# A change to a kernel

A Trainium2 kernel in raw Bass. Each change is traced through the code before it is run; then its result is given, and at the end why.

## The inputs

From the reference program:

~~~python
kernel_name = 'mk_seq_postln_d1_jaxref_r4_5f08f1'
~~~

The reference program's inputs, by name, type and shape:

~~~text
L0_attn_x: float32 [2, 2048, 256]
L0_attn_w_in: float32 [256, 1288]
L0_attn_conv_w: float32 [768, 4]
L0_attn_conv_b: float32 [768]
L0_attn_dt_bias: float32 [8]
L0_attn_a_log: float32 [8]
L0_attn_d_skip: float32 [8]
L0_attn_norm_w: float32 [512]
L0_attn_w_out: float32 [512, 256]
L0_attn_w_fc: float32 [256, 1024]
L0_attn_w_proj: float32 [1024, 256]
L0_ffn_w1_w: float32 [1024, 256]
L0_ffn_w1_s: float32 [1024]
L0_ffn_w2_w: float32 [1024, 256]
L0_ffn_w2_s: float32 [1024]
L0_ffn_h1_w: float32 [1024, 1024]
L0_ffn_h1_s: float32 [1024]
L0_ffn_h2_w: float32 [1024, 1024]
L0_ffn_h2_s: float32 [1024]
L0_ffn_w3_w: float32 [256, 1024]
L0_ffn_w3_s: float32 [256]
~~~

## The kernel

This version passes the check below. Parts that the changes do not touch are left out, as marked.

~~~python
from contextlib import ExitStack
import concourse.bass as bass
from concourse import mybir
F32 = mybir.dt.float32
F32R = mybir.dt.float32r
I32 = mybir.dt.int32
BF16 = mybir.dt.bfloat16
ALU = mybir.AluOpType
ACT = mybir.ActivationFunctionType
AX = mybir.AxisListType
P = 128
TILE = 512
CH = TILE // P
D = 256
KD = D // P
INNER = 512
KI = INNER // P
HEADS = 8
HDIM = INNER // HEADS
CONV = INNER + 2 * P
MC = CONV // P
TAPS = 4
HALO = TAPS - 1
PROJ = 2 * INNER + 2 * P + HEADS
HID = 4 * D
KH = HID // P
# ... lines 27 to 31 left out
CONV_ORDER = (4, 0, 1, 2, 3, 5)
# ... lines 33 to 53 left out
HEAD = orders([f"xbc{m}" for m in CONV_ORDER] + [f"z{c}" for c in range(CH)], ["dtv"])
FIRST = orders(act_items(False, True), dve_items(True))
# ... lines 56 to 58 left out
ACT_BANKS, DVE_BANKS = 2, 3
# ... lines 60 to 66 left out
class Where:
# ... lines 68 to 71 left out
    def act(self, name):
        return self.base[0] + self.orders[0].index(name)
    def dve(self, name):
        return self.base[1] + self.orders[1].index(name)
    def hi(self, name):
# ... lines 77 to 81 left out
def ge(eng, s, value):
    if not (isinstance(value, int) and value <= 0):
        eng.wait_ge(s, value)
def post_ln_block(nc, x, x_t, w_in, conv_w, conv_b, dt_bias, a_log, d_skip, norm_w, w_out, w_fc, w_proj,
                  w_ffn, s1, s2, sh1, sh2, s3, out, seq_len):
    N = x.shape[0]
    TILES = N // TILE
    SEQ_TILES = seq_len // TILE
    PIECE = FFN_WORDS // TILES
    HALVES = 2
    PART = PIECE // HALVES
    LOW = PIECE // CHECKS
    assert PIECE * TILES == FFN_WORDS and LOW * CHECKS == PIECE and CHECKS == 2 * HALVES
    w_head, w_first = Where(HEAD, 0, ()), Where(FIRST, 0, (HEAD,))
# ... lines 96 to 99 left out
    with ctx:
        def sb(name, shape, dt=F32, into=ctx):
            return into.enter_context(nc.sbuf_tensor(name, shape, dt))
        def sem(name):
            return ctx.enter_context(nc.semaphore(name))
        class Steps:
            def __init__(self, eng, s, base):
                self.eng, self.s, self.base, self.n = eng, s, base, 0
            def mark(self, ins):
                self.n += 1
                ins.then_inc(self.s, 1)
                return self.n
            def wait(self, n):
                self.eng.wait_ge(self.s, self.base + n)
            def link(self, ins):
                self.wait(self.mark(ins))
        def layer_norm_stats(step, src, bn, mv, eps):
# ... lines 117 to 125 left out
            step.link(ts(mv[:, 1, :], mv[:, 1, :], 1.0 / D, eps, ALU.mult, ALU.add))
            return nc.vector.scalar_tensor_tensor(out=mv[:, 1, :], in0=mv[:, 2, :], scalar=0.25,
                                                  in1=mv[:, 1, :], op0=ALU.mult, op1=ALU.add)
        STAT_STEPS = CH + 6
        rows = lambda ap, at: (ap.rearrange("n f -> (n f)")[bass.ds(at, TILE * D)]
                               .rearrange("(c p f) -> p c f", p=P, f=D))
# ... lines 132 to 137 stand in the diff
        lowsum = sb("lowsum", [P, TILES * CHECKS])
        w_in_hi, w_in_lo = sb("w_in_hi", [P, KD, PROJ], F32R), sb("w_in_lo", [P, KD, PROJ], F32R)
        w1_sb, w2_sb = (w[:].rearrange("p k n -> p (k n)")[:, 0:KD * HID].rearrange("p (k n) -> p k n", k=KD)
                        for w in (w_in_hi, w_in_lo))
        x_in = sb("x_in", [P, CH, D])
# ... lines 143 to 148 stand in the diff
        s_wlo = sem("weight_lo_ready")
        s_nega = sem("neg_a_ready")
# ... lines 151 to 154 left out
        def load_ffn(sp, name, dst, s):
            at, k, n = FFN_COLS[name]
            sp.dma_start(dst[:].bitcast(F32), raw[:, at:at + k * n].rearrange("p (k n) -> p k n", k=k)).then_inc(s, 16)
        a_ctx = ctx.enter_context(ExitStack())
        A = lambda name, shape, dt=F32: sb(name, shape, dt, a_ctx)
# ... lines 160 to 166 left out
        w_fc_hi, w_fc_lo = A("w_fc_hi", [P, KD, HID], F32R), A("w_fc_lo", [P, KD, HID], F32R)
        w_pj_hi, w_pj_lo = A("w_pj_hi", [P, KH, D], F32R), A("w_pj_lo", [P, KH, D], F32R)
        conv_w_sb, conv_b_sb = A("conv_w_sb", [P, MC, TAPS]), A("conv_b_sb", [P, MC])
        dt_bias_b, neg_a, dskip_b = A("dt_bias_b", [P, HEADS]), A("neg_a", [P, HEADS]), A("dskip_b", [P, HEADS])
        norm_w_sb, a_log_b = A("norm_w_sb", [P, KI]), A("a_log_b", [P, HEADS])
        x_res = A("x_res", [P, CH, D])
        junk = A("junk", [P, INNER])
        xT = A("xT", [P, KD, TILE])
        x_rstd = A("x_rstd", [P, TILE])
        xnT_hi, xnT_lo = A("xnT_hi", [P, KD, TILE], F32R), A("xnT_lo", [P, KD, TILE], F32R)
        xp = A("xp", [P, MC, HALO + TILE])
        xc = A("xc", [P, MC, TILE])
        z_s = A("z_s", [P, CH, INNER])
        w_dt = A("w_dt", [P, KD, 2 * HEADS], F32R)
# ... lines 181 to 186 left out
        ssx, lnx, rsx, ssy, lny, rsy, ssh, lnh, r2h = (stat[:, i, :] for i in range(9))
        bn, mv, rsv = A("bn", [P, CH, 6]), A("mv", [P, 3, CH]), A("rsv", [P, CH])
        cum_l, cum_s = A("cum_l", [P, P], F32R), A("cum_s", [P, P], F32R)
        to_l, from_s = A("to_l", [P, HEADS, P], F32R), A("from_s", [P, CH, P], F32R)
        E = A("E", [P, 2, HEADS, P])
        GB = A("GB", [P, 2, 2 * P])
        xt, u, ud, y = (A(n, [P, 2, INNER]) for n in ("xt", "u", "ud", "y"))
        S = A("S", [P, 2, INNER])
        tmp = A("tmp", [P, INNER])
# ... lines 196 to 205 stand in the diff
        xh = chk_xh[:, PART:].rearrange("p (c n) -> p c n", c=CH)
        st_bank = banks[5]
# ... lines 208 to 215 stand in the diff
        s_xT = sem("xT_loaded")
        s_rsx = sem("x_rstd_ready")
        s_rsd = sem("x_rstd_stored")
        s_rsl = sem("x_rstd_spread")
        s_xn = sem("xn_ready")
        s_xnh = sem("xn_hi_ready")
        s_xnl = sem("xn_lo_ready")
# ... lines 223 to 227 left out
        s_ad = sem("act_item_drained")
        s_di = sem("dve_item_ready")
# ... lines 230 to 235 left out
        s_vdt = sem("dt_bias_step")
        s_wdt = sem("dt_weights_ready")
        s_cv = sem("conv_ready")
        s_xc = sem("xc_ready")
        s_halo = sem("halo_kept")
        s_start = sem("halo_and_state_cleared")
# ... lines 242 to 271 left out
        s_ds = sem("dve_step")
# ... lines 273 to 275 left out
        with nc.Block() as block:
            @block.sync
            def _(sp):
                def load_x(t, at):
                    ge(sp, s_rsx, t)
                    src = x.rearrange("n f -> (n f)")[bass.ds(at, TILE * D)].rearrange("(p c f) -> p c f", c=CH, f=D)
                    sp.dma_start(x_in[:], src).then_inc(s_x, 16)
                def load_xT(t, at):
                    ge(sp, s_xnl, t)
                    sp.dma_start(xT[:], x_t[:, bass.ds(at, TILE)].rearrange("(k p) n -> p k n", p=P)).then_inc(s_xT, 16)
                def spread_rstd(t):
# ... lines 287 to 293 stand in the diff
                    ge(sp, s_xh, t)
                    sp.dma_start(x_res[:], rows(x, at)).then_inc(s_xres, 16)
                def load_half(n, at):
                    ge(sp, s_sum, 2 * n)
                    sp.dma_start(chk, w_ffn[:, bass.ds(at, PART)]).then_inc(s_chk, 16)
                def copy_piece(at):
                    sp.dma_start(raw[:, bass.ds(at, PIECE)], w_ffn[:, bass.ds(at, PIECE)]).then_inc(s_raw, 16)
                def store_x1(t, at):
# ... lines 302 to 324 stand in the diff
                load_x(2, 2 * TILE * D)
                load_half(2, 2 * PART)
                def tile(i, at, at_x, at_xT, at_out, piece, half, next_half):
                    load_residual(i, at)
                    if at_xT is not None:
# ... lines 330 to 357 left out
                sp.wait_ge(s_rsx, TILES)
                sp.wait_ge(s_x1o, 16 * (TILES - 1) + 1)
                sp.dma_start(x_in[:], rows(x1_dram, 0)).then_inc(s_x1i, 16)
                store_x1(TILES - 1, (TILES - 1) * TILE * D)
            @block.tensor
            def _(pe):
# ... lines 364 to 375 left out
                def xbc(w, m):
                    b = act_item(w, f"xbc{m}")
                    cols = slice(INNER + m * P, INNER + (m + 1) * P)
                    for k in range(KD):
                        last = three(b[:], w_in_hi[:, k, cols], w_in_lo[:, k, cols],
                                     xnT_hi[:, k, :], xnT_lo[:, k, :], k == 0, k == KD - 1)
                    last.then_inc(s_ai, 1)
# ... lines 383 to 414 left out
                def exponents(w, i, c, n):
# ... lines 416 to 418 left out
                    src = to_l[:, n * 4:n * 4 + 4, :].rearrange("p h l -> p (h l)")
                    pe.matmul(b[:], from_s[:, c, :], src, start=True, stop=True).then_inc(s_di, 1)
                def sums(t):
                    pe.wait_ge(s_a, t + 1)
                    pe.wait_ge(s_sup, CH * t + 1)
                    pe.matmul(st_bank[:, 0:P], a4[:].rearrange("p r n -> p (r n)"), tri_mid[:], start=True, stop=True)
                    for n, tri in enumerate((tri_le, tri_gt)):
                        last = pe.matmul(st_bank[:, P + n * CH * HEADS:P + (n + 1) * CH * HEADS], tri[:], a, start=True,
                                         stop=True)
                    last.then_inc(s_cum, 1)
# ... lines 429 to 485 left out
                def iteration(w, i, mlp, more):
# ... lines 487 to 512 left out
                    if mlp:
                        fc(w, 5)
                    turn_x(w, i, 2)
                    if mlp:
                        proj(i - 1, 4)
# ... lines 518 to 523 stand in the diff
                        proj(i - 1, 5)
                    turn_y(w, i, 1)
# ... lines 526 to 528 left out
                    if mlp:
# ... lines 530 to 559 left out
                    if more:
                        sums(i + 1)
                        z_rows(w, 2)
                    turn_h(w, 0)
# ... lines 564 to 584 stand in the diff
                iteration(w_last, TILES - 1, True, False)
                proj(TILES - 1, 0)
# ... lines 587 to 592 left out
            def _(act):
                LOG_EXP = "natural_log_exp_and_others"
                act.sem_inc(s_ad, ACT_BANKS)
# ... lines 596 to 598 left out
                    act.wait_ge(s_ai, w.act(name) + 1)
                    return banks[w.act_bank(name)]
# ... lines 601 to 613 stand in the diff
                    nc.scalar.activation(flat3(xnT_hi), flat3(xT), ACT.Copy).then_inc(s_xnh, 1)
                def xbc(w, t, m):
                    b = item(w, f"xbc{m}")
                    if m == CONV_ORDER[0]:
                        ge(act, s_halo, t)
                    nc.scalar.activation(xp[:, m, HALO:], b[:], ACT.Copy)
                    nc.scalar.activation(xc[:, m, :], b[:], ACT.Copy,
                                         scale=conv_w_sb[:, m, TAPS - 1:TAPS]).then_inc(s_ad, 1)
                def softplus(step, w):
                    act.wait_ge(s_dd, w.dve("dtv") + 1 + DVE_BANKS)
                    step.link(nc.scalar.activation(ab_dt, v_dt, ACT.Abs))
                    step.link(nc.scalar.activation(e_dt, ab_dt, ACT.Exp, scale=-1.0))
                    nc.scalar.activation(ln_dt, e_dt, ACT.Ln, bias=eps[:, 2:3]).then_inc(s_dtl, 1)
                def z_silu(w, t, c):
                    b = item(w, f"z{c}")
                    if c == 0:
                        ge(act, s_y, CH * t)
                    nc.scalar.activation(z_s[:, c, :], b[:], ACT.Silu).then_inc(s_ad, 1)
                def conv_silu(t, n):
                    m = CONV_ORDER[n]
                    act.wait_ge(s_cv, MC * t + n + 1)
                    nc.scalar.activation(xc[:, m, :], xc[:, m, :], ACT.Silu,
                                         bias=conv_b_sb[:, m:m + 1]).then_inc(s_xc, 1)
                def rows(w, i, c):
                    b = item(w, f"xt{c}")
                    if c >= 2:
                        act.wait_ge(s_skip, CH * i + c - 1)
                    nc.scalar.activation(xt[:, c % 2, :], b[:], ACT.Copy).then_inc(s_ad, 1)
                def scores(w, i, c):
# ... lines 643 to 646 left out
                    nc.scalar.activation(GB[:, c % 2, :], b[:, 0:2 * P], ACT.Copy).then_inc(s_ad, 1)
# ... lines 648 to 669 left out
                def low_sum(i, n):
                    act.wait_ge(s_low, CHECKS * i + n + 1)
                    part = chk[:, n % HALVES * LOW:(n % HALVES + 1) * LOW]
                    nc.scalar.activation(part, part.bitcast(I32), ACT.Copy,
                                         accum_out=lowsum[:, bass.ds(CHECKS * i + n, 1)]).then_inc(s_sum, 1)
                def hT(w):
# ... lines 676 to 686 left out
                def fc(w, t, j):
# ... lines 688 to 690 left out
                    nc.scalar.activation(m_fc[:, j % 2, :], b[:], ACT.Relu).then_inc(s_ad, 1)
                def fc_square(w, t, j):
                    m = m_fc[:, j % 2, :]
                    act.wait_ge(s_ad, w.act(f"fc{j}") + 1 + ACT_BANKS)
                    nc.scalar.activation(m, m, ACT.Square).then_inc(s_m, 1)
                    if j >= MB:
# ... lines 697 to 702 stand in the diff
                    step = Steps(act, s_as, X_STEPS + DT_STEPS + per * i)
                    rows(w, i, 0)
                    if mlp:
                        fc_square(before, i - 1, 2)
                    scores(w, i, 0)
# ... lines 708 to 713 stand in the diff
                        x_rms(step, i + 1)
                    low_sum(i, 0)
                    if mlp:
                        fc(w, i - 1, 3)
                    rows(w, i, 1)
                    if mlp:
# ... lines 720 to 725 stand in the diff
                    low_sum(i, 1)
                    yT(w, 0)
                    if mlp:
                        fc(w, i - 1, 5)
                    rows(w, i, 2)
                    if mlp:
# ... lines 732 to 737 stand in the diff
                    if mlp:
                        fc(w, i - 1, 6)
                        fc_square(w, i - 1, 6)
                    yT(w, 1)
                    if mlp:
# ... lines 743 to 767 left out
                    if more:
                        z_silu(w, i + 1, 0)
                        conv_silu(i + 1, 0)
                        z_silu(w, i + 1, 1)
# ... lines 772 to 783 stand in the diff
                        conv_silu(i + 1, 4)
                    fc_square(w, i, 1)
                    fc(w, i, 2)
                    if more:
                        conv_silu(i + 1, 5)
                    assert step.n == (per if more else C_STEPS), step.n
# ... lines 790 to 820 stand in the diff
                with act.Fori(2, TILES - 1) as i:
                    iteration(w_loop(i), i, w_loop(i - 1), True)
# ... lines 823 to 829 left out
            def _(pool):
                pool.memset(ident[:], 0.0).then_inc(s_masks, 1)
                pool.memset(ones[:], 1.0).then_inc(s_masks, 1)
# ... lines 833 to 840 left out
                pool.affine_select(out=tri_gt[:], in_=ones[:], compare_op=ALU.is_gt, fill=0.0, base=0,
                                   pattern=[[-1, P]], channel_multiplier=1).then_inc(s_masks, 1)
                pool.affine_select(out=half, in_=ones[:], compare_op=ALU.is_ge, fill=0.0, base=P // 2 - 1,
                                   pattern=[[0, P]], channel_multiplier=-1).then_inc(s_masks, 1)
                pool.memset(rsv[:], 0.0).then_inc(s_masks, 1)
# ... lines 846 to 863 stand in the diff
                        to_l[:], cum_l[:].bitcast(F32).unsqueeze(1).broadcast_to([P, HEADS, P]),
                        own_head[:].unsqueeze(2).broadcast_to([P, HEADS, P]), ALU.mult).then_inc(s_dop, 1)
                    nc.gpsimd.tensor_tensor(
                        from_s[:], cum_s[:].bitcast(F32).unsqueeze(1).broadcast_to([P, CH, P]),
                        own_chunk[:].unsqueeze(2).broadcast_to([P, CH, P]), ALU.mult).then_inc(s_dop, 1)
# ... lines 869 to 872 left out
                def m_lo_part(t, j):
                    pool.wait_ge(s_mh, KH * t + j + 1)
                    nc.gpsimd.tensor_tensor(m_lo[:, j % MB, :], m_fc[:, j % 2, :], m_hi[:, j % MB, :].bitcast(F32),
                                            ALU.subtract).then_inc(s_ml, 1)
                def chunk_totals(i):
                    pool.wait_ge(s_dec, i + 1)
                    nc.gpsimd.tensor_tensor(dec[:, 2, :], dec[:, 0, :], dec[:, 1, :], ALU.mult).then_inc(s_tot, 1)
                def make_u(w, i, c):
                    pool.wait_ge(s_ad, w.act(f"xt{c}") + 1 + ACT_BANKS)
                    if c >= 2:
                        pool.wait_ge(s_si, CH * i + c - 1)
                    nc.gpsimd.tensor_tensor(heads(u[:, c % 2, :]), heads(xt[:, c % 2, :]),
                                            bc(dt[:, c * HEADS:(c + 1) * HEADS]), ALU.mult).then_inc(s_u, 1)
                def make_ud(w, i, c):
                    pool.wait_ge(s_u, CH * i + c + 1)
                    nc.gpsimd.tensor_tensor(heads(ud[:, c % 2, :]), heads(u[:, c % 2, :]),
                                            bc(dec[:, 1, c * HEADS:(c + 1) * HEADS]), ALU.mult).then_inc(s_ud, 1)
                def make_skip(w, i, c):
# ... lines 891 to 893 left out
                    nc.gpsimd.tensor_tensor(heads(y[:, c % 2, :]), heads(xt[:, c % 2, :]), bc(dskip_b[:]),
                                            ALU.mult).then_inc(s_skip, 1)
                def decay_state(i, c):
# ... lines 897 to 900 left out
                    nc.gpsimd.tensor_tensor(heads(S[:, o, :]), heads(S[:, b, :]),
                                            bc(dec[:, 2, c * HEADS:(c + 1) * HEADS]), ALU.mult).then_inc(s_sdec, 1)
                def iteration(w, i, mlp, more, norm):
                    make_u(w, i, 0)
# ... lines 905 to 916 stand in the diff
                    if norm:
                        x1_rstd(i - 2)
# ... lines 919 to 924 stand in the diff
                    make_u(w, i, 3)
                    make_ud(w, i, 3)
                    make_skip(w, i, 3)
                    decay_state(i, 3)
# ... lines 929 to 935 stand in the diff
                    iteration(w_loop(i), i, True, True, True)
# ... lines 937 to 942 left out
            def _(dve):
                dve.sem_inc(s_dd, DVE_BANKS)
                dve.sem_inc(s_sup, 1)
                dve.sem_inc(s_pjd, 1)
# ... lines 947 to 953 stand in the diff
                    dve.wait_ge(s_di, w.dve(name) + 1)
                    return banks[w.dve_bank(name)]
                def lo_part(w, name, hi, lo):
                    dve.wait_ge(s_hi, w.hi(name) + 1)
                    nc.vector.tensor_tensor(lo, banks[w.dve_bank(name)][:], hi.bitcast(F32),
# ... lines 959 to 965 stand in the diff
                    dve.wait_ge(s_xnh, t + 1)
                    nc.vector.tensor_tensor(flat3(xnT_lo), flat3(xT), flat3(xnT_hi).bitcast(F32),
                                            ALU.subtract).then_inc(s_xnl, 1)
                def tap(step, w, t, m, n):
                    if n == 0:
                        dve.wait_ge(s_ad, w.act(f"xbc{m}") + 1 + ACT_BANKS)
                    else:
                        step.wait(taps[m])
                    ins = nc.vector.scalar_tensor_tensor(out=xc[:, m, :], in0=xp[:, m, n:n + TILE],
                                                         scalar=conv_w_sb[:, m, n:n + 1], in1=xc[:, m, :],
                                                         op0=ALU.mult, op1=ALU.add)
                    if n == TAPS - 2:
                        ins.then_inc(s_cv, 1)
                    else:
                        taps[m] = step.mark(ins)
                def bias_dt(w, t):
                    b = item(w, "dtv")[:, 0:CH * 2 * HEADS].rearrange("p (c n) -> p c n", c=CH)
                    nc.vector.tensor_tensor(chunks(v_dt), b[:, :, HEADS:], per_chunk(dt_bias_b[:]),
                                            ALU.add).then_inc(s_vdt, 1)
                    dve.wait_ge(s_vdt, t + 1)
                    nc.vector.tensor_tensor(chunks(v_dt), b[:, :, 0:HEADS], chunks(v_dt), ALU.add).then_inc(s_dd, 1)
                def dt_and_a(step, t):
                    dve.wait_ge(s_dtl, t + 1)
                    step.link(nc.vector.tensor_scalar(c_dt, e_dt, 1.0, -1.0, ALU.add, ALU.add))
                    step.link(nc.vector.tensor_tensor(r_dt, e_dt, c_dt, ALU.subtract))
                    step.link(nc.vector.tensor_tensor(l_dt, ln_dt, r_dt, ALU.add))
                    step.link(nc.vector.scalar_tensor_tensor(out=dt, in0=v_dt, scalar=0.0, in1=l_dt,
                                                             op0=ALU.max, op1=ALU.add))
                    nc.vector.tensor_tensor(a4[:].rearrange("p r (c h) -> p r c h", c=CH),
                                            chunks(dt).unsqueeze(1).broadcast_to([P, 4, CH, HEADS]),
                                            neg_a[:].unsqueeze(1).unsqueeze(1).broadcast_to([P, 4, CH, HEADS]),
                                            ALU.mult).then_inc(s_a, 1)
                def sums_lo(t):
                    dve.wait_ge(s_chi, 2 * t + 2)
                    for n, dst in enumerate((cum_l, cum_s)):
                        r = slice(n * 64 + 32, n * 64 + 64)
                        nc.vector.tensor_tensor(dst[r, :], st_bank[r, 0:P], dst[r, :].bitcast(F32),
                                                ALU.subtract).then_inc(s_clo, 1)
# ... lines 1004 to 1032 left out
                def state(step, i, c):
# ... lines 1034 to 1036 left out
                    ins = nc.vector.tensor_tensor(o, o, st_bank[:], ALU.add)
# ... lines 1038 to 1049 left out
                def add_out(w, i, c):
# ... lines 1051 to 1055 left out
                    nc.vector.scalar_tensor_tensor(out=h[:, c, :], in0=b[:, 0:D], scalar=rsy[:, c:c + 1],
                                                   in1=x_res[:, c, :], op0=ALU.mult, op1=ALU.add).then_inc(s_dd, 1)
                def low_bits(i, n):
                    if n % HALVES == 0:
                        dve.wait_ge(s_chk, 32 * i + 16 * (n // HALVES) + 16)
                    part = chk[:, n % HALVES * LOW:(n % HALVES + 1) * LOW].bitcast(I32)
                    nc.vector.tensor_scalar(part, part, LOW_BITS, None,
                                            ALU.bitwise_and).then_inc(s_low, 1)
                def hT(w):
                    for k in range(KD):
                        lo_part(w, f"hT{k}", hT_hi[:, k, :], hT_lo[:, k, :])
                def m_lo_part(t, j):
                    dve.wait_ge(s_mh, KH * t + j + 1)
                    nc.vector.tensor_tensor(m_lo[:, j % MB, :], m_fc[:, j % 2, :], m_hi[:, j % MB, :].bitcast(F32),
                                            ALU.subtract).then_inc(s_mld, 1)
                def x_plus_h(t, w):
                    dve.wait_ge(s_dd, w.dve(f"wo{CH - 1}") + 1 + DVE_BANKS)
                    nc.vector.tensor_tensor(xh, x_res[:], h[:], ALU.add).then_inc(s_xh, 1)
                def sum_x1(t):
# ... lines 1075 to 1078 left out
                    for c in range(CH):
                        nc.vector.scalar_tensor_tensor(
                            out=x1[:, c, :], in0=pj_banks[c // 2][:, (c % 2) * D:(c % 2 + 1) * D],
                            scalar=r2h[:, c:c + 1], in1=xh[:, c, :], op0=ALU.mult, op1=ALU.add).then_inc(s_pjd, 1)
# ... lines 1083 to 1087 left out
                def scale_x1(t):
                    dve.wait_ge(s_rsv, t + 1)
                    for c in range(CH):
                        nc.vector.tensor_scalar(x1[:, c, :], x1[:, c, :], mv[:, 0, c:c + 1], rsv[:, c:c + 1],
                                                ALU.subtract, ALU.mult).then_inc(s_x1, 1)
# ... lines 1093 to 1099 stand in the diff
                    y_off(w, i, 0)
                    y_diag(step, w, i, 0)
# ... lines 1102 to 1180 left out
                    assert step.n == (per if more else CM_STEPS), step.n
                nc.vector.memset(keep[:], -1).then_inc(s_start, 1)
                for n, t in enumerate(range(SEQ_TILES - 1, TILES, SEQ_TILES)):
# ... lines 1184 to 1190 stand in the diff
                nc.vector.tensor_reduce(own_chunk[:], ident[:].rearrange("p (r c h) -> p c r h", c=CH, h=HEADS),
                                        AX.XY, ALU.add).then_inc(s_own, 1)
# ... lines 1193 to 1240 stand in the diff
                    iteration(w_loop(i), i, w_loop(i - 1), True, True)
                iteration(w_last, TILES - 1, w_loop(TILES - 2), False, True)
# ... lines 1243 to 1292 left out
        with nc.Block() as block:
            @block.sync
            def _(sp):
# ... lines 1296 to 1318 left out
            def _(pe):
# ... lines 1320 to 1332 left out
                def tile(i, exact, more, first):
                    def two(o, w, hi, lo, first, last, rows_out=False):
                        for n, v in enumerate((lo, hi)):
                            ww, vv = (w, v) if exact else (w.bitcast(F32), v.bitcast(F32))
                            a_, b_ = (vv, ww) if rows_out else (ww, vv)
                            ins = pe.matmul(o, a_, b_, start=first and n == 0, stop=last and n == 1,
# ... lines 1339 to 1396 left out
            def _(act):
# ... lines 1398 to 1428 left out
            def _(pool):
# ... lines 1430 to 1434 left out
            def _(dve):
# ... lines 1436 to 1449 left out
                def tile(i, more, first):
                    def lo(n, hi, lo):
# ... lines 1452 to 1472 left out
                    for n in range(KH, 3 * KH):
                        dve.wait_ge(s_gd, NBA * i + n + 1 + B_ACT_BANKS)
                        hi, lo_ = (hB_hi, hB_lo) if n < 2 * KH else (hA_hi, hA_lo)
# ... lines 1476 to 1546 left out
~~~

## The check

Each version is built for the chip and then run in the instruction-level simulator with its race detector on. The run must end, and the outputs must be finite and agree with the reference within bounds. A version can fail by a data race, a semaphore race, a deadlock, NaN or inf, wrong values, a read of memory that it has not written, or a refusal by the build. The simulator fills memory that was never written with NaN and refuses most reads of bytes that still belong to an earlier tile. The race detector takes semaphore waits and drains, with what follows from them, as order. Queue order serves between TensorE's matmuls and transposes, except in the row-tile case below; on another engine it does not order a compute instruction's write after an earlier compute instruction's read, whatever the distance. It also counts as data races, when nothing orders them, two engines on one PSUM bank and 32-partition quadrant, reads included; two matmuls from different row tiles of one tiling mode into one bank and quadrant; and two Pool instructions in which different Q7 cores both read or both write the same 16 partitions, the cores being counted from each operand's start partition. A wait on an engine's compute instruction covers its earlier compute instructions. Most reads of SBUF or PSUM bytes last written under another tensor's name are refused, padding included.

## Change 1, to the kernel above

~~~diff
--- before.py
+++ after.py
@@ -132,6 +132,7 @@
         banks = [ctx.enter_context(nc.psum_tensor(f"bank{i}", [P, 512], F32)) for i in range(8)]
         raw = nc.dram_tensor("ffn_raw", (P, FFN_WORDS), F32, kind="Internal").ap()
         rs_dram = nc.dram_tensor("x_rstd_row", (1, TILE), F32, kind="Internal").ap()
+        mlp_raw = nc.dram_tensor("mlp_raw", (2, P, KD * HID), F32, kind="Internal").ap()
         x1_dram = nc.dram_tensor("x1_rows", (N, D), F32, kind="Internal").ap()
         ident, ones = sb("ident", [P, P]), sb("ones", [P, P])
         eps = sb("eps", [P, 4])
@@ -143,6 +144,17 @@
         scale = sb("scale", [P, 4, KH])
         s_params = sem("params_loaded")
         s_masks = sem("masks_ready")
+        s_mraw = sem("mlp_weights_copied")
+        s_xh0 = sem("x_half_loaded")
+        s_diag = sem("x_rstd_diagonal_ready")
+        s_rs0 = sem("x_rstd_spread_by_pe")
+        s_xn0 = sem("xn_half_ready")
+        s_xnh0 = sem("xn_half_hi_ready")
+        s_xnl0 = sem("xn_half_lo_ready")
+        s_wz = sem("w_z_staged")
+        s_whx, s_wlx = sem("w_xbc_hi_ready"), sem("w_xbc_lo_ready")
+        s_cvp = sem("conv_ready_by_pool")
+        s_ptap = sem("pool_tap_step")
         s_stage = [sem(f"{n}_staged") for n in ("w_in", "w_out", "w_fc", "w_proj")]
         s_nw = sem("w_out_scaled")
         s_whi = sem("weight_hi_ready")
@@ -196,10 +208,12 @@
         half = tmp[:, 0:P]
         yT_hi, yT_lo = A("yT_hi", [P, KI, P], F32R), A("yT_lo", [P, KI, P], F32R)
         h = A("h", [P, CH, D])
-        hT_hi, hT_lo = A("hT_hi", [P, KD, TILE], F32R), A("hT_lo", [P, KD, TILE], F32R)
+        hT = A("hT", [P, 2, KD, TILE], F32R)
+        hT_hi, hT_lo = hT[:, 0], hT[:, 1]
         MB = 3
         m_fc = A("m_fc", [P, 2, TILE])
-        m_hi, m_lo = A("m_hi", [P, MB, TILE], F32R), A("m_lo", [P, MB, TILE], F32R)
+        m = A("m", [P, 2, MB, TILE], F32R)
+        m_hi, m_lo = m[:, 0], m[:, 1]
         x1 = A("x1", [P, CH, D])
         chk_xh = A("chk_xh", [P, PART + CH * D])
         chk = chk_xh[:, 0:PART]
@@ -208,8 +222,10 @@
         pj_banks = banks[6:8]
         staged = [(xp[:].rearrange("p m n -> p (m n)")[:, 0:KD * PROJ], w_in_hi, w_in_lo, w_in),
                   (x1[:].rearrange("p c n -> p (c n)"), w_out_hi, w_out_lo, w_out),
-                  (E[:].rearrange("p b h n -> p (b h n)"), w_fc_hi, w_fc_lo, w_fc),
-                  (chk_xh[:, 0:KH * D], w_pj_hi, w_pj_lo, w_proj)]
+                  (hT[:].rearrange("p b k n -> p (b k n)").bitcast(F32), w_fc_hi, w_fc_lo, w_fc),
+                  (m[:].rearrange("p b j n -> p (b j n)")[:, 0:KH * D].bitcast(F32), w_pj_hi, w_pj_lo, w_proj)]
+        w_in_st = staged[0][0].rearrange("p (k n) -> p k n", k=KD)
+        XBC, Z = slice(INNER, PROJ), slice(0, INNER)
         flat3 = lambda ap: ap[:].rearrange("p k n -> p (k n)")
         s_x = sem("x_loaded")
         s_xres = sem("x_kept")
@@ -287,7 +303,7 @@
                     row = rs_dram[0, :]
                     sp.wait_ge(s_rsx, t + 1)
                     sp.dma_start(row.rearrange("(p c) -> p c", c=CH), rsx).then_inc(s_rsd, 16)
-                    sp.wait_ge(s_rsd, 16 * t + 16)
+                    sp.wait_ge(s_rsd, 16 * t)
                     ge(sp, s_xn, t)
                     sp.dma_start(x_rstd[:], row.partition_broadcast(P)).then_inc(s_rsl, 16)
                 def load_residual(t, at):
@@ -302,23 +318,31 @@
                     sp.wait_ge(s_x1, CH * t + CH)
                     sp.dma_start(rows(x1_dram, at), x1[:]).then_inc(s_x1o, 16)
                 sp.sem_inc(s_x1o, 1)
-                load_x(0, 0)
+                for n, sm_ in enumerate((s_xh0, s_x)):
+                    part = rows(x, 0)[:, 2 * n:2 * n + 2, :]
+                    sp.dma_start(x_in[:, 2 * n:2 * n + 2, :], part).then_inc(sm_, 16)
+                w_in_rows = w_in.rearrange("(k p) n -> p k n", p=P)
+                sp.dma_start(w_in_st[:, :, XBC], w_in_rows[:, :, XBC]).then_inc(s_stage[0], 16)
                 load_xT(0, 0)
-                for (dst, hi, lo, src), s in zip(staged, s_stage):
-                    sp.dma_start(dst.rearrange("p (k n) -> p k n", n=src.shape[1]),
-                                 src.rearrange("(k p) n -> p k n", p=P)).then_inc(s, 16)
-                    if s is s_stage[0]:
-                        for dst, src in ((a_log_b, a_log.partition_broadcast(P)),
-                                         (dt_bias_b, dt_bias.partition_broadcast(P)),
-                                         (dskip_b, d_skip.partition_broadcast(P)),
-                                         (norm_w_sb, norm_w), (conv_w_sb, conv_w), (conv_b_sb, conv_b)):
-                            sp.dma_start(dst[:], src).then_inc(s_params, 16)
-                spread_rstd(0)
+                for dst, src in ((a_log_b, a_log.partition_broadcast(P)),
+                                 (dt_bias_b, dt_bias.partition_broadcast(P)),
+                                 (dskip_b, d_skip.partition_broadcast(P)),
+                                 (norm_w_sb, norm_w), (conv_w_sb, conv_w), (conv_b_sb, conv_b)):
+                    sp.dma_start(dst[:], src).then_inc(s_params, 16)
+                sp.dma_start(w_in_st[:, :, Z], w_in_rows[:, :, Z]).then_inc(s_wz, 16)
+                dst, hi, lo, src = staged[1]
+                sp.dma_start(dst.rearrange("p (k n) -> p k n", n=D), src.rearrange("(k p) n -> p k n", p=P)).then_inc(s_stage[1], 16)
+                for n in (2, 3):
+                    src = staged[n][3]
+                    part = mlp_raw[n - 2].rearrange("p (k n) -> p k n", n=src.shape[1])
+                    sp.dma_start(part, src.rearrange("(k p) n -> p k n", p=P)).then_inc(s_mraw, 16)
+                sp.wait_ge(s_mraw, 32)
+                for n in (2, 3):
+                    sp.dma_start(staged[n][0], mlp_raw[n - 2]).then_inc(s_stage[n], 16)
                 load_residual(0, 0)
                 load_x(1, TILE * D)
                 load_xT(1, TILE)
                 spread_rstd(1)
-                sp.wait_ge(s_wlo, len(staged))
                 load_half(0, 0)
                 copy_piece(0)
                 load_half(1, PART)
@@ -518,6 +542,8 @@
                     turn_b(w, i, 2)
                     exponents(w, i, 2, 0)
                     exponents(w, i, 2, 1)
+                    if not mlp:
+                        pe.wait_ge(s_wlo, 2)
                     out_rows(w, i, 0)
                     if mlp:
                         fc(w, 6)
@@ -564,21 +590,30 @@
                     turn_h(w, 1)
                     if more:
                         z_rows(w, 3)
+                    if not mlp:
+                        pe.wait_ge(s_wlo, 3)
                     fc(w, 0, w)
                     fc(w, 1)
                     fc(w, 2)
                 pe.wait_ge(s_masks, MASKS)
                 w = w_head
+                pe.wait_ge(s_diag, CH)
+                pe.matmul(pj_banks[0][:], ones[:], y[:].rearrange("p b n -> p (b n)")[:, 0:TILE], start=True,
+                          stop=True).then_inc(s_rs0, 1)
                 pe.wait_ge(s_wdt, 2)
+                pe.wait_ge(s_xnl0, 1)
                 dt_rows(w, 0)
+                pe.wait_ge(s_wlx, 1)
+                for m in CONV_ORDER[:3]:
+                    xbc(w, m)
+                sums(0)
+                for m in CONV_ORDER[3:]:
+                    xbc(w, m)
                 pe.wait_ge(s_wlo, 1)
-                for m in CONV_ORDER:
-                    xbc(w, m)
                 for c in range(CH):
                     z_rows(w, c)
-                sums(0)
-                pe.wait_ge(s_wlo, len(staged))
                 iteration(w_first, 0, False, True)
+                pe.wait_ge(s_wlo, 4)
                 iteration(w_loop(1), 1, True, True)
                 with pe.Fori(2, TILES - 1) as i:
                     iteration(w_loop(i), i, True, True)
@@ -601,13 +636,15 @@
                 def hi_part(w, name, dst):
                     act.wait_ge(s_di, w.dve(name) + 1)
                     nc.scalar.activation(dst, banks[w.dve_bank(name)][:], ACT.Copy).then_inc(s_hi, 1)
-                def x_rms(step, t):
-                    act.wait_ge(s_x, 16 * t + 16)
+                def x_rms(step, t, halves=False):
+                    act.wait_ge(s_xh0 if halves else s_x, 16 * t + 16)
                     for c in range(CH):
+                        if halves and c == CH // 2:
+                            act.wait_ge(s_x, 16)
                         step.link(nc.scalar.activation(junk[:, 0:D], x_in[:, c, :], ACT.Square,
                                                        accum_out=ssx[:, c:c + 1]))
                     step.link(nc.scalar.activation(lnx, ssx, ACT.Ln, scale=1.0 / D, bias=eps[:, 0:1]))
-                    ge(act, s_rsd, 16 * t)
+                    ge(act, s_rsd, 16 * t - 16)
                     nc.scalar.activation(rsx, lnx, ACT.Exp, scale=-0.5).then_inc(s_rsx, 1)
                 def xn_hi(t):
                     act.wait_ge(s_xn, t + 1)
@@ -697,6 +734,11 @@
                         act.wait_ge(s_pj, KH * t + j - MB + 1)
                     act.wait_ge(s_m, KH * t + j + 1)
                     nc.scalar.activation(m_hi[:, j % MB, :], m, ACT.Copy).then_inc(s_mh, 1)
+                def split_hi(n):
+                    act.wait_ge(s_stage[n], 16)
+                    if n == 1:
+                        act.wait_ge(s_nw, KI)
+                    nc.scalar.activation(flat3(staged[n][1]), staged[n][0], ACT.Copy).then_inc(s_whi, 1)
                 def iteration(w, i, before, more):
                     mlp = before is not None
                     per = C_STEPS + X_STEPS + DT_STEPS
@@ -708,6 +750,8 @@
                     act.preload_act_table_set(LOG_EXP)
                     chunk_decays(i)
                     decays(w, i, 0)
+                    if not mlp:
+                        split_hi(1)
                     if mlp:
                         h_rms(i - 1, before)
                     if more:
@@ -720,6 +764,8 @@
                         fc_square(w, i - 1, 3)
                     scores(w, i, 1)
                     decays(w, i, 1)
+                    if not mlp:
+                        split_hi(2)
                     if mlp:
                         fc(w, i - 1, 4)
                         fc_square(w, i - 1, 4)
@@ -732,6 +778,8 @@
                         fc_square(w, i - 1, 5)
                     scores(w, i, 2)
                     decays(w, i, 2)
+                    if not mlp:
+                        split_hi(3)
                     if more:
                         xn_hi(i + 1)
                     gate_rms(step, w, i, 0)
@@ -772,12 +820,16 @@
                         conv_silu(i + 1, 1)
                         sums_hi(i + 1)
                         z_silu(w, i + 1, 2)
+                    if not mlp:
+                        act.wait_ge(s_wlo, 3)
                     hT(w)
                     if more:
                         z_silu(w, i + 1, 3)
                         conv_silu(i + 1, 2)
                         conv_silu(i + 1, 3)
                     fc(w, i, 0)
+                    if not mlp:
+                        act.wait_ge(s_wlo, 4)
                     fc_square(w, i, 0)
                     fc(w, i, 1)
                     if more:
@@ -790,31 +842,37 @@
                 step = Steps(act, s_as, 0)
                 act.preload_act_table_set(LOG_EXP)
                 act.wait_ge(s_masks, MASKS)
-                x_rms(step, 0)
+                x_rms(step, 0, halves=True)
                 act.wait_ge(s_stage[0], 16)
-                staged_dt = staged[0][0].rearrange("p (k n) -> p k n", k=KD)[:, :, PROJ - HEADS:]
-                nc.scalar.activation(w_dt[:, :, 0:HEADS], staged_dt, ACT.Copy).then_inc(s_wdt, 1)
-                nc.scalar.activation(flat3(w_in_hi), staged[0][0], ACT.Copy).then_inc(s_whi, 1)
-                w = w_head
-                xn_hi(0)
+                nc.scalar.activation(w_dt[:, :, 0:HEADS], w_in_st[:, :, PROJ - HEADS:], ACT.Copy).then_inc(s_wdt, 1)
+                nc.scalar.activation(w_in_hi[:, :, XBC], w_in_st[:, :, XBC], ACT.Copy).then_inc(s_whx, 1)
+                for k, (ready, done) in enumerate(((s_xn0, s_xnh0), (s_xn, s_xnh))):
+                    act.wait_ge(ready, 1)
+                    nc.scalar.activation(xnT_hi[:, k, :], xT[:, k, :], ACT.Copy).then_inc(done, 1)
                 act.wait_ge(s_params, 96)
                 nc.scalar.activation(neg_a[:], a_log_b[:], ACT.Exp).then_inc(s_nega, 1)
-                for j, m in enumerate(CONV_ORDER):
+                act.wait_ge(s_wz, 16)
+                nc.scalar.activation(w_in_hi[:, :, Z], w_in_st[:, :, Z], ACT.Copy).then_inc(s_whi, 1)
+                w = w_head
+                act.wait_ge(s_wlo, 1)
+                softplus(step, w)
+                for m in CONV_ORDER[:3]:
                     xbc(w, 0, m)
-                    if j == 3:
-                        softplus(step, w)
-                    if j % 2:
-                        n = j // 2 + 1
-                        act.wait_ge(s_stage[n], 16)
-                        if n == 1:
-                            act.wait_ge(s_nw, KI)
-                        nc.scalar.activation(flat3(staged[n][1]), staged[n][0], ACT.Copy).then_inc(s_whi, 1)
-                for c in range(CH):
-                    z_silu(w, 0, c)
-                for n in range(MC):
-                    conv_silu(0, n)
                 sums_hi(0)
-                act.wait_ge(s_wlo, len(staged))
+                for m in CONV_ORDER[3:]:
+                    xbc(w, 0, m)
+                head_silu = lambda ready, n, m: (act.wait_ge(ready, n), nc.scalar.activation(
+                    xc[:, m, :], xc[:, m, :], ACT.Silu, bias=conv_b_sb[:, m:m + 1]).then_inc(s_xc, 1))
+                head_silu(s_cv, 2, 4)
+                head_silu(s_cv, 3, 0)
+                z_silu(w, 0, 0)
+                head_silu(s_cv, 4, 2)
+                z_silu(w, 0, 1)
+                head_silu(s_cvp, 1, 1)
+                z_silu(w, 0, 2)
+                head_silu(s_cv, 5, 3)
+                z_silu(w, 0, 3)
+                head_silu(s_cv, 6, 5)
                 assert step.n == X_STEPS + DT_STEPS
                 iteration(w_first, 0, None, True)
                 iteration(w_loop(1), 1, w_first, True)
@@ -846,18 +904,18 @@
                 pool.wait_ge(s_masks, MASKS - 2)
                 nc.gpsimd.tensor_scalar(never[:], tri_le[:], -1.0, FAR, ALU.add, ALU.mult).then_inc(s_masks, 1)
                 nc.gpsimd.tensor_tensor(tri_mid[:], tri_le[:], half, ALU.subtract).then_inc(s_masks, 1)
-                for n in range(1, len(staged)):
-                    st, hi, lo, _ = staged[n]
-                    pool.wait_ge(s_wlo, n)
-                    pool.wait_ge(s_whi, n + 1)
-                    nc.gpsimd.tensor_tensor(flat3(lo), st, flat3(hi).bitcast(F32), ALU.subtract).then_inc(s_wlo, 1)
+                pool.wait_ge(s_whx, 1)
+                nc.gpsimd.tensor_tensor(w_in_lo[:, :, XBC], w_in_st[:, :, XBC], w_in_hi[:, :, XBC].bitcast(F32),
+                                        ALU.subtract).then_inc(s_wlx, 1)
+                pool.wait_ge(s_whi, 1)
+                nc.gpsimd.tensor_tensor(w_in_lo[:, :, Z], w_in_st[:, :, Z], w_in_hi[:, :, Z].bitcast(F32),
+                                        ALU.subtract).then_inc(s_wlo, 1)
                 bc = lambda ap: ap.unsqueeze(2).broadcast_to([P, HEADS, HDIM])
                 heads = lambda ap: ap.rearrange("p (h d) -> p h d", h=HEADS)
                 def decay_operands(w, t):
                     pool.wait_ge(s_clo, 2 * t + 2)
                     if w is None:
                         pool.wait_ge(s_own, 4)
-                        pool.wait_ge(s_wlo, len(staged))
                     else:
                         pool.wait_ge(s_di, w.dve(f"dhi{CH - 1}") + 1)
                     nc.gpsimd.tensor_tensor(
@@ -905,12 +963,16 @@
                     chunk_totals(i)
                     make_ud(w, i, 0)
                     make_skip(w, i, 0)
+                    if not mlp:
+                        split_lo(1)
                     if mlp:
                         m_lo_part(i - 1, 2)
                     decay_state(i, 0)
                     make_u(w, i, 1)
                     make_ud(w, i, 1)
                     make_skip(w, i, 1)
+                    if not mlp:
+                        split_lo(2)
                     if mlp:
                         m_lo_part(i - 1, 4)
                     decay_state(i, 1)
@@ -919,6 +981,8 @@
                     make_u(w, i, 2)
                     make_ud(w, i, 2)
                     make_skip(w, i, 2)
+                    if not mlp:
+                        split_lo(3)
                     if mlp:
                         m_lo_part(i - 1, 6)
                     decay_state(i, 2)
@@ -929,7 +993,26 @@
                     m_lo_part(i, 0)
                     if more:
                         decay_operands(w, i + 1)
+                def head_taps(m):
+                    pool.wait_ge(s_ad, w_head.act(f"xbc{m}") + 1 + ACT_BANKS)
+                    for n in range(TAPS - 1):
+                        part = u[:, n % 2, :]
+                        nc.gpsimd.tensor_tensor(part, xp[:, m, n:n + TILE],
+                                                conv_w_sb[:, m, n:n + 1].broadcast_to([P, TILE]), ALU.mult).then_inc(s_ptap, 1)
+                        pool.wait_ge(s_ptap, 2 * n + 1)
+                        ins = nc.gpsimd.tensor_tensor(xc[:, m, :], xc[:, m, :], part, ALU.add)
+                        if n == TAPS - 2:
+                            ins.then_inc(s_cvp, 1)
+                        else:
+                            ins.then_inc(s_ptap, 1)
+                            pool.wait_ge(s_ptap, 2 * n + 2)
+                pool.wait_ge(s_start, 2 + TILES // SEQ_TILES)
+                head_taps(1)
                 decay_operands(None, 0)
+                def split_lo(n):
+                    st, hi, lo, _ = staged[n]
+                    pool.wait_ge(s_whi, n + 1)
+                    nc.gpsimd.tensor_tensor(flat3(lo), st, flat3(hi).bitcast(F32), ALU.subtract).then_inc(s_wlo, 1)
                 iteration(w_first, 0, False, True, False)
                 iteration(w_loop(1), 1, True, True, False)
                 with pool.Fori(2, TILES - 1) as i:
@@ -947,7 +1030,7 @@
                 heads = lambda ap: ap.rearrange("p (h d) -> p h d", h=HEADS)
                 per_chunk = lambda ap: ap.unsqueeze(1).broadcast_to([P, CH, HEADS])
                 chunks = lambda ap: ap.rearrange("p (c h) -> p c h", c=CH)
-                F_STEPS = MC * (TAPS - 2) + 4
+                F_STEPS, HEAD_STEPS = MC * (TAPS - 2) + 4, (MC - 1) * (TAPS - 2) + 4
                 taps = {}
                 CM_STEPS = CH + 1
                 def item(w, name):
@@ -959,7 +1042,7 @@
                                             ALU.subtract).then_inc(s_dd, 1)
                 def norm_x(t):
                     dve.wait_ge(s_xT, 16 * t + 16)
-                    dve.wait_ge(s_rsl, 16 * t + 16)
+                    dve.wait_ge(s_rsl, 16 * t)
                     nc.vector.tensor_tensor(xT[:], xT[:], x_rstd[:].unsqueeze(1).broadcast_to([P, KD, TILE]),
                                             ALU.mult).then_inc(s_xn, 1)
                 def xn_lo(t):
@@ -1093,7 +1176,7 @@
                 def iteration(w, i, before, more, norm):
                     mlp = before is not None
                     per = F_STEPS + CM_STEPS
-                    step = Steps(dve, s_ds, F_STEPS + per * i)
+                    step = Steps(dve, s_ds, HEAD_STEPS + per * i)
                     mask_exponents(w, 0)
                     low_bits(i, 0)
                     scores(w, i, 0)
@@ -1184,7 +1267,7 @@
                     dve.wait_ge(s_start, n + 1)
                     nc.vector.memset(keep[:, t:t + 1], 0).then_inc(s_start, 1)
                 step = Steps(dve, s_ds, 0)
-                norm_x(0)
+                dve.sem_inc(s_cv, 1)
                 dve.wait_ge(s_masks, MASKS)
                 nc.vector.reduce_sum(own_head[:], ident[:].rearrange("p (j h) -> p h j", h=HEADS),
                                      AX.X).then_inc(s_own, 1)
@@ -1193,48 +1276,48 @@
                 nc.vector.memset(cum_l[P // 2:P, :].bitcast(F32), -1.0).then_inc(s_own, 1)
                 nc.vector.memset(cum_s[0:P // 2, :].bitcast(F32), 1.0).then_inc(s_own, 1)
                 w = w_head
+                dve.wait_ge(s_rsx, 1)
+                for c in range(CH):
+                    nc.vector.tensor_scalar(y[:].rearrange("p b n -> p (b n)")[:, c * P:(c + 1) * P], ident[:],
+                                            rsx[:, c:c + 1], None, ALU.mult).then_inc(s_diag, 1)
                 dve.wait_ge(s_wdt, 1)
-                staged_dt = staged[0][0].rearrange("p (k n) -> p k n", k=KD)[:, :, PROJ - HEADS:]
-                nc.vector.tensor_tensor(w_dt[:, :, HEADS:], staged_dt, w_dt[:, :, 0:HEADS].bitcast(F32),
+                nc.vector.tensor_tensor(w_dt[:, :, HEADS:], w_in_st[:, :, PROJ - HEADS:], w_dt[:, :, 0:HEADS].bitcast(F32),
                                         ALU.subtract).then_inc(s_wdt, 1)
-                dve.wait_ge(s_whi, 1)
-                nc.vector.tensor_tensor(flat3(w_in_lo), staged[0][0], flat3(w_in_hi).bitcast(F32),
-                                        ALU.subtract).then_inc(s_wlo, 1)
-                xn_lo(0)
+                dve.wait_ge(s_xT, 16)
+                dve.wait_ge(s_rs0, 1)
+                for k, done in enumerate((s_xn0, s_xn)):
+                    nc.vector.tensor_tensor(xT[:, k, :], xT[:, k, :], pj_banks[0][:], ALU.mult).then_inc(done, 1)
+                for k, (ready, done) in enumerate(((s_xnh0, s_xnl0), (s_xnh, s_xnl))):
+                    dve.wait_ge(ready, 1)
+                    nc.vector.tensor_tensor(xnT_lo[:, k, :], xT[:, k, :], xnT_hi[:, k, :].bitcast(F32),
+                                            ALU.subtract).then_inc(done, 1)
+                bias_dt(w, 0)
+                dve.wait_ge(s_params, 96)
+                dve.wait_ge(s_nega, 1)
+                nc.vector.tensor_scalar(neg_a[:], neg_a[:], -1.0, None, ALU.mult).then_inc(s_nega, 1)
+                dve.wait_ge(s_wlo, 1)
+                nc.vector.memset(xp[:, :, 0:HALO], 0.0).then_inc(s_start, 1)
+                dve.wait_ge(s_start, 2 + TILES // SEQ_TILES)
+                dve.wait_ge(s_nega, 2)
+                dt_and_a(step, 0)
+                for n in range(TAPS - 1):
+                    tap(step, w, 0, 4, n)
+                for n in range(TAPS - 1):
+                    tap(step, w, 0, 0, n)
+                sums_lo(0)
                 dve.wait_ge(s_stage[1], 16)
-                dve.wait_ge(s_params, 96)
                 for k in range(KI):
                     part = staged[1][0][:, k * D:(k + 1) * D]
                     nc.vector.tensor_scalar(part, part, norm_w_sb[:, k:k + 1], None, ALU.mult).then_inc(s_nw, 1)
-                dve.wait_ge(s_wlo, 1)
-                nc.vector.memset(xp[:, :, 0:HALO], 0.0).then_inc(s_start, 1)
-                dve.wait_ge(s_nega, 1)
-                nc.vector.tensor_scalar(neg_a[:], neg_a[:], -1.0, None, ALU.mult).then_inc(s_nega, 1)
-                dve.wait_ge(s_start, 2 + TILES // SEQ_TILES)
-                bias_dt(w, 0)
-                tap(step, w, 0, 4, 0)
-                tap(step, w, 0, 0, 0)
-                tap(step, w, 0, 4, 1)
-                tap(step, w, 0, 0, 1)
-                tap(step, w, 0, 4, 2)
-                tap(step, w, 0, 0, 2)
-                tap(step, w, 0, 1, 0)
-                tap(step, w, 0, 2, 0)
-                tap(step, w, 0, 1, 1)
-                tap(step, w, 0, 2, 1)
-                tap(step, w, 0, 1, 2)
-                tap(step, w, 0, 2, 2)
-                dve.wait_ge(s_nega, 2)
-                dt_and_a(step, 0)
-                tap(step, w, 0, 3, 0)
-                tap(step, w, 0, 5, 0)
-                tap(step, w, 0, 3, 1)
-                tap(step, w, 0, 5, 1)
-                tap(step, w, 0, 3, 2)
-                tap(step, w, 0, 5, 2)
+                for n in range(TAPS - 1):
+                    tap(step, w, 0, 2, n)
+                for n in range(TAPS - 1):
+                    tap(step, w, 0, 3, n)
+                for n in range(TAPS - 1):
+                    tap(step, w, 0, 5, n)
+                dve.wait_ge(s_cvp, 1)
                 halo(0)
-                sums_lo(0)
-                assert step.n == F_STEPS
+                assert step.n == HEAD_STEPS
                 iteration(w_first, 0, None, True, False)
                 iteration(w_loop(1), 1, w_first, True, False)
                 with dve.Fori(2, TILES - 1) as i:
~~~

### Trace

1. The diff, hunk by hunk.
   - New DRAM `mlp_raw`; new semaphores `s_mraw`, `s_xh0`, `s_diag`, `s_rs0`, `s_xn0`, `s_xnh0`, `s_xnl0`, `s_wz`, `s_whx`, `s_wlx`, `s_cvp`, `s_ptap`.
   - `hT` and `m` become joint tensors and staging for `w_fc` and `w_proj`, in place of `E` and `chk_xh`.
   - SP: halved x load, split `w_in` load, parameters, MLP staging through DRAM; `spread_rstd(0)` and the `s_wlo` wait go.
   - PE: ones-times-diagonal matmul into bank 6, new `s_wlo` waits, `sums(0)` moved between xbc items.
   - ACT: half waits in `x_rms`, `split_hi` inside iteration 0, new head order.
   - Pool: `w_in_lo` in two parts, `head_taps(1)`, `split_lo`.
   - DVE: diagonal, split norm, reordered head, `HEAD_STEPS`.

2. Shapes of the new views. `hT` holds 2·2·512 = 2048 words per partition and `KD * HID` = 2048. `m` holds 2·3·512 = 3072, of which `KH * D` = 2048 are used. `XBC` is 512..1288 and `Z` is 0..512, together all 1288 columns, dt included. These fit.

3. Is the rstd layout right? The head loads `rows(x, 0)`, so `x_in[p, c]` is token 128c+p. The diagonal puts `rsx[:, c]` on columns 128c..128c+127, and the ones matmul makes every row of bank 6 equal rstd of token 128c+j at that column. This agrees with the column order of `xT`. PE waits `s_diag` at 4 and DVE waits `s_rs0` at 1. Later Pool writes of `y` follow `s_ad` for xt0, which follows later PE work. Closed.

4. Counts of `s_rsd` and `s_rsl`, one trip fewer. At t=1 the store brings `s_rsd` to 16 and SP waits 16; `norm_x(1)` waits `s_rsl` at 16. `x_rms(2)` waits 16·2−16 = 16, which is the store of t=1. For t=1 there is no wait, but ACT has passed `s_xn0`, which DVE posts after its diagonal reads of `rsx`. Closed. `s_x` reaches 16 in the head and 32 for t=1, as `x_rms(1)` asks.

5. Could a write of `xp` overtake reads of the staged `w_in`? ACT waits `s_wlo` at 1 before xbc, and Pool posts it after both subtractions. DVE's `w_dt` read is earlier than its `bias_dt`, on whose `s_dd` ACT's softplus waits. DVE's halo memset also follows `s_wlo` at 1. No collision.

6. Convolution counts. `dve.sem_inc(s_cv, 1)` gives 1; maps 4, 0, 2, 3, 5 give 2, 3, 4, 5, 6, which match the `head_silu` waits, and 6 is the base later tiles expect. `s_ptap` goes 1, 2 (n=0), 3, 4 (n=1), 5 (n=2), matching 2n+1 and 2n+2. Map 1's inputs follow `s_ad` for xbc1 and the full `s_start`; ACT waits `s_cvp`, and so does DVE before `halo(0)`. DVE steps: 4 + 5·2 = 14 = `HEAD_STEPS`. Each tap after the first waits on `taps[m]`.
   The silu order becomes 4, 0, 2, 1, 3, 5. The PE waits on `s_xc` are left out. After five increments the set is the same as in the old order, and the bank for xt0 needs z2 drained, which ACT does after map 1.

7. Staging in iteration 0. `s_whi` runs 1 (Z), 2, 3, 4 and Pool's `split_lo(n)` waits n+1; `s_wlo` runs 1..4. PE waits 2 before `out_rows`, 3 before `fc`, 4 before iteration 1's proj. ACT waits 3 before `hT` and 4 before `fc_square`, so the staging is not overwritten early; DVE and Pool writes there follow `s_hi` or `s_mh`. `split_hi(1)`, `(2)`, `(3)` stand after `decays` 0, 1, 2, whose exponents PE issues before its wait at 2. No cycle appears in the printed lines. `mlp_raw` is read only after `s_mraw` reaches the full 32.

8. The head's parameter reads. The removed DVE block had `dve.wait_ge(s_params, 96)` ahead of the `w_out` scaling, and hence ahead of `bias_dt(w, 0)`. The new order is:
   ~~~python
   bias_dt(w, 0)
   dve.wait_ge(s_params, 96)
   ~~~
   `bias_dt` runs `nc.vector.tensor_tensor(chunks(v_dt), b[:, :, HEADS:], per_chunk(dt_bias_b[:]), ALU.add)`. `dt_bias_b` is filled by the second of the six DMAs that post `s_params`. Does anything earlier order that DMA before the read?

9. Paths into `bias_dt` are tested one at a time.
   - Inside it, `item(w, "dtv")` waits only `s_di`, from PE's `dt_rows`.
   - PE's printed waits before that are `s_masks`, `s_diag`, `s_wdt` at 2 and `s_xnl0`; the body of `dt_rows` is left out, but its operands are `w_dt` and the xn tensors.
   - DVE's own waits are `s_start`, `s_masks`, `s_rsx`, `s_wdt`, `s_xT`, `s_rs0`, `s_xnh0` and `s_xnh`.
   - ACT posts `s_rsx`, `s_wdt`, `s_xnh0` and `s_xnh` before its own `act.wait_ge(s_params, 96)`, which follows the hi loop. Its waits up to there are masks, the x halves, its own steps on `s_as`, `s_stage[0]` and the xn semaphores.
   - Pool has no part in this chain except the masks.
   So no printed wait on `s_params` precedes the read.

10. Could DMA order close it? The parameter DMAs are issued on SP after `load_xT(0, 0)`, so `s_xT` at 16 speaks of an earlier DMA. The Trainium skill's DMA page says completion is not FIFO per issuing engine and that only the full semaphore count shows the data landed. The wait one line below comes after the read. The DMA write of `dt_bias_b` and DVE's read are unordered.

11. Form of the failure. The parameter DMAs are small and issued early, while `bias_dt` follows the rstd chain, the `w_dt` copies, the norm and the dt matmul. The bytes have probably landed in the simulated run, so values would likely be right; the detector, which for this pair of a DMA on SP and a DVE read accepts only waits and what follows from them, still reports the pair. A late DMA would instead give a read of unwritten bytes, less likely.

12. The remaining parameter reads: `a_log_b`, `conv_w_sb` and `conv_b_sb` on ACT follow its wait on `s_params`; on Pool `conv_w_sb` and `dskip_b` follow `s_ad`; on DVE taps and `norm_w_sb` follow the wait. Only `dt_bias_b` is exposed.

13. Weighing: counts, layouts and staging close on the printed lines, while `dt_bias_b` is read ahead of its only wait on every schedule. The forecast is a data race between the `dt_bias` load and `bias_dt`. An ordering could hide only in omitted lines, such as those of `dt_rows`, and nothing there needs the parameters.

Verdict before the run: it fails with a data race (chance of passing: 10 in 100).

### Result

The version failed with a data race.

~~~text
RaceCondition: Single-core race (core 0)
READ(dt_bias_b) without proper synchronization with prior op WRITE(dt_bias_b) that updates params_loaded to 32, but this READ only waited on params_loaded >= 0. The prior op is SDMA packets on HWDGE queue of SP (qSPDynamicHW) engines 0,1,2,3,4,5,6,7,8,9,10,11,12,13,14,15 (#5 on engine 0).
Prior Instruction I-58 :  SP DMACopy out=[dt.float32@dt_bias_b_set:[[8, 128], [1, 8]]] in=[dt.float32@dt_bias_set:[[0, 128], [1, 8]]] queue=qSPDynamicHW mode=Copy oob_is_err=True cce_op=AluOpType.bypass single_packet=False ant_dge_precooked=True  update:S[params_loaded]+=16
Current Instruction I-3699 : DVE TensorTensor wait:S[dve_item_ready]>=1 out=[dt.float32@sm_set:[[256, 128], [1, 32]]] in=[dt.float32@bank2_set+8:[[512, 128], [16, 4], [1, 8]], dt.float32@dt_bias_b_set:[[8, 128], [0, 4], [1, 8]]] op=AluOpType.add  update:S[dt_bias_step]++1
~~~

## Trying a fix

Steps 8 to 10 found this fault: the message's WRITE(dt_bias_b), bringing `params_loaded` to 32, is the second parameter DMA, and I-3699 is the first add of `bias_dt(w, 0)`. The repair puts DVE's full `s_params` wait of 96 before that read.

~~~diff
--- before.py
+++ after.py
@@ -1292,6 +1292,6 @@
                     nc.vector.tensor_tensor(xnT_lo[:, k, :], xT[:, k, :], xnT_hi[:, k, :].bitcast(F32),
                                             ALU.subtract).then_inc(done, 1)
+                dve.wait_ge(s_params, 96)
                 bias_dt(w, 0)
-                dve.wait_ge(s_params, 96)
                 dve.wait_ge(s_nega, 1)
                 nc.vector.tensor_scalar(neg_a[:], neg_a[:], -1.0, None, ALU.mult).then_inc(s_nega, 1)
~~~

The wait now asks for all six parameter DMAs, so `dt_bias_b` has landed before the add reads it. SP issues them without waiting for DVE's later work, so the moved wait adds no cycle, and no count changes. The other printed parameter reads already follow a wait of 96. The remaining risk is a second fault further on, in the new head order or in the staging of iteration 0, where several bodies are left out; the printed waits there close. Chance of passing: 85 in 100.

The patched version passed the check.

The run confirms that DVE's wait of 96 before `bias_dt(w, 0)` closes the race and that the moved wait brings no cycle; the patched version was not run on a chip. It cures the fault and keeps the whole change. `bias_dt` again waits for all six parameter DMAs, as before the change, though it needs one. A semaphore of its own for the `dt_bias` load would avoid that, and the waits for 96 would then have to ask for 80.

## Why change 1 failed

The deciding rule is from the Trainium skill's page on DMA: only the full semaphore count shows that data has landed. Before the change, the same DVE wait stood ahead of the `w_out` scaling loop, and `bias_dt` came after it. A chip has no other order here either: with a late DMA the add would read bytes that the load has not yet written. No run shows how often that happens.

The trace in hindsight. Steps 8 to 10 decided it: the moved wait, the search for another path, and the rejection of DMA issue order.

Step 9 rested partly on the left-out body of `dt_rows`; the message shows that nothing there ordered the load. Step 6 rested on left-out PE waits on `s_xc`, and step 7's freedom from a cycle on printed lines only; the patched version keeps both, and its run ends and passes. Step 11's guess that the bytes had landed in time fits the result, which is a race and not a read of unwritten bytes.

To carry over. When a prologue is reordered, check for each moved read of a DMA-loaded parameter that a wait for the full count of its semaphore, on that engine or through a chain, still comes before the read. A wait one line below does not cover it.
